# A change to a kernel

A Trainium2 kernel in raw Bass. Each change is traced through the code before it is run; then its result is given, and at the end why.

## The inputs

From the reference program:

~~~python
kernel_name = 'mk_hybrid_d1_jaxref_r4_0b1111'
~~~

The reference program's inputs, by name, type and shape:

~~~text
L0_attn_a_x: float32 [8, 512, 256]
L0_attn_a_Win: float32 [256, 512]
L0_attn_a_bin_: float32 [512]
L0_attn_a_Bp: float32 [512, 16]
L0_attn_a_Cp: float32 [16, 512]
L0_attn_a_Dp: float32 [512]
L0_attn_a_Wout: float32 [512, 256]
L0_attn_a_bout: float32 [256]
L0_attn_b_context: float32 [2, 512, 256]
L0_attn_b_Wqkvu: float32 [1024, 256]
L0_attn_b_bqkvu: float32 [1024]
L0_attn_b_Wout: float32 [256, 256]
L0_attn_b_bout: float32 [256]
L0_attn_b_theta: float32 [16, 1, 16]
L0_attn_b_ln_w: float32 [256]
L0_attn_b_ln_b: float32 [256]
L0_ffn_Wg: float32 [256, 8]
L0_ffn_bg: float32 [8]
L0_ffn_We: float32 [8, 256, 256]
L0_ffn_be: float32 [8, 256]
~~~

## The kernel

This version passes the check below. Parts that the changes do not touch are left out, as marked.

~~~python
from contextlib import ExitStack
import numpy as np
import concourse.bass as bass
from concourse import mybir
ALU = mybir.AluOpType
ACT = mybir.ActivationFunctionType
AX = mybir.AxisListType
F32 = mybir.dt.float32
F32R = mybir.dt.float32r
BF16 = mybir.dt.bfloat16
U32 = mybir.dt.uint32
I32 = mybir.dt.int32
P = 128
B, L, D = 8, 512, 256
T = L // P
KD = D // P
DI = 512
MI = DI // P
DS = 16
DH = 16
# ... lines 21 to 27 stand in the diff
LPAD = 16
DECAY = 0.9
EPS = 1e-5
SENTINEL = -3.0e38
TWO_PI_1, TWO_PI_2 = 6.28125, 0.0019350051879882812
TWO_PI_3 = float(2 * np.pi - TWO_PI_1 - TWO_PI_2)
# ... lines 34 to 36 left out
def columns(*widths):
    at, out = 0, {}
    for name, w in widths:
        out[name] = (at, at + w)
        at += w
    return out, at
CON, CON_W = columns(("ident", P), ("mask", P), ("pos", L), ("before", P), ("expert", NE), ("first", NE), ("lane", 1),
                     ("place", B * T), ("tile", TILES), ("sel2", 2))
PAR, PAR_W = columns(("bin", MI), ("dp", MI), ("bp", MI * DS), ("cp", MI * DS), ("bq", KD), ("bu", KD), ("theta", KD),
                     ("lnw", KD), ("lnb", KD), ("bg", NE), ("wg", KD * NE))
ROWS, ROWS_W = columns(("bkv", 2 * D), ("bout", D), ("bo", D))
def shape_constants():
    c = np.zeros((P, CON_W), np.float32)
    c[:, slice(*CON["ident"])] = np.eye(P)
    c[:, slice(*CON["mask"])] = np.kron(np.eye(P // DH), np.ones((DH, DH)))
    c[:, slice(*CON["pos"])] = np.arange(L)[None, :]
    c[0:2, slice(*CON["sel2"])] = [[0, 1], [1, -1]]
    c[:, slice(*CON["before"])] = np.triu(np.ones((P, P)), 1)
    c[:, slice(*CON["expert"])] = np.arange(NE)[None, :]
    c[:, slice(*CON["first"])] = np.arange(NE)[None, :] * ROOM * P
    c[:, slice(*CON["lane"])] = np.arange(P)[:, None]
    c[:, slice(*CON["place"])] = 2 * (np.arange(B * T)[None, :] * P + np.arange(P)[:, None]) + 1
    c[:, slice(*CON["tile"])] = np.arange(TILES)[None, :]
    return c
def build(nc, x, consts, params, win, wout, wqkvu, wo, we, be2, rows2, slots, chosen, out):
    with ExitStack() as ctx:
        def sb(name, shape, dt=F32):
            return ctx.enter_context(nc.sbuf_tensor(name, shape, dt))
        def sem(name):
            return ctx.enter_context(nc.semaphore(name))
        X = sb("X", [P, B * T, D])
        con, par = sb("con", [P, CON_W]), sb("par", [P, PAR_W])
        ident, head_mask, pos, expert, first_slot, lane, place, tile = (
            con[:, slice(*CON[n])] for n in ("ident", "mask", "pos", "expert", "first", "lane", "place", "tile"))
        sel2 = CON["sel2"][0]
        bin_s, dp_s, bq_s, bu_s, theta_s, lnw_s, lnb_s, bg_s, wg_s = (
            par[:, slice(*PAR[n])] for n in ("bin", "dp", "bq", "bu", "theta", "lnw", "lnb", "bg", "wg"))
        win_h, win_l = sb("win_h", [P, KD, DI], F32R), sb("win_l", [P, KD, DI], F32R)
        wq_h, wq_l = sb("wq_h", [P, KD, 4 * D], F32R), sb("wq_l", [P, KD, 4 * D], F32R)
        we_h, we_l = sb("we_h", [P, KD, NE * D], F32R), sb("we_l", [P, KD, NE * D], F32R)
        be_rows, rows = sb("be_rows", [2, NE * D], F32R), sb("rows", [2, ROWS_W], F32R)
        ones_f, ones2 = sb("ones_f", [2, P]), sb("ones2", [2, P], F32R)
        wout_s, wo_s = sb("wout_s", [P, MI, D]), sb("wo_s", [P, KD, D])
        bc_s, g_s = sb("bc_s", [P, MI * DS]), sb("g_s", [P, MI])
        decay, minus_half = sb("decay", [P, L]), sb("minus_half", [P, T])
        cosT, sinT = sb("cosT", [P, KD, L]), sb("sinT", [P, KD, L])
        cosN, sinN = sb("cosN", [P, T, D]), sb("sinN", [P, T, D])
        stats, mv = sb("stats", [P, T, 6]), sb("mv", [P, T, 2])
        veps, rstd = sb("veps", [P, T]), sb("rstd", [P, T])
        XN = sb("XN", [P, T, D])
        XH, XL = sb("XH", [P, KD, L], F32R), sb("XL", [P, KD, L], F32R)
        work = sb("work", [P, 12 * 1024])
        def part(k, n, w):
            return work[:, k * 1024:k * 1024 + n * w].rearrange("p (n w) -> p n w", n=n)
        XI, XG, SG = part(0, MI, L), part(2, MI, L), part(4, MI, L)
        Y = [part(6, MI, L), part(8, MI, L)]
        SQ, QC, QS = part(0, KD, L), part(1, KD, L), part(2, KD, L)
        KS, KC, KSN, V = part(3, T, D), part(4, T, D), part(5, T, D), part(6, T, D)
        KVM = part(7, 2 * KD, P)
# ... lines 96 to 104 stand in the diff
        be_raw = work[0:2, 10 * 1024:12 * 1024]
        wq_raw = [cosN[:].rearrange("p t d -> p (t d)"), sinN[:].rearrange("p t d -> p (t d)")]
        rows_raw = cosT[0:2, :, :].rearrange("p k l -> p (k l)")
        rstats, rmv = sb("rstats", [P, T, 6]), sb("rmv", [P, T, 2])
        rveps, rrstd = sb("rveps", [P, T]), sb("rrstd", [P, T])
        XNR = [sb(f"XNR{i}", [P, T, ROW]) for i in range(2)]
        XT = sb("XT", [P, KD, L])
        LGX, M8, MIX = sb("LGX", [P, T, LPAD]), sb("M8", [P, T, 8]), sb("MIX", [P, T, 8], U32)
        EI, GAP = sb("EI", [P, T, 2]), sb("GAP", [P, T])
        MASK, BOTH = sb("MASK", [P, T, 2, NE], BF16), sb("BOTH", [P, T, NE], BF16)
        POS, PICK, SLOT = sb("POS", [P, T, NE]), sb("PICK", [P, T, 2, NE]), sb("SLOT", [P, T, 2])
        IDX = [sb(f"IDX{i}", [P, 2 * T], U32) for i in range(2)]
        before, ones_b = sb("before", [P, P], BF16), sb("ones_b", [P, P], BF16)
        NEXT = sb("NEXT", [P, NE])
        PAD = sb("PAD", [P, ROW])
        PADI = sb("PADI", [P, NE], U32)
        CNT, NT, CI, ones_e = sb("CNT", [P, NE]), sb("NT", [P, NE]), sb("CI", [P, NE]), sb("ones_e", [P, NE])
# ... lines 122 to 133 stand in the diff
        ld_we = [sem("ld_we0"), sem("ld_we1")]
        fills_p, fills_v = sem("fills_p"), sem("fills_v")
        win_hi, win_lo, wq_hi, wq_lo, we_hi, we_lo = (
            sem(n) for n in ("win_hi", "win_lo", "wq_hi", "wq_lo", "we_hi", "we_lo"))
        rows_hi, rows_a, rows_done, bc_done, g_done = (sem(n) for n in ("rows_hi", "rows_a", "rows_done", "bc_done", "g_done"))
        before_done = sem("before_done")
        arg_step, arg_done, trig_done, trig_t, trig_n = (sem(n) for n in ("arg_step", "arg_done", "trig_done", "trig_t", "trig_n"))
        st_done, mv_done, rs_add, rs_done = sem("st_done"), sem("mv_done"), sem("rs_add"), sem("rs_done")
        xn_done, t_done, hi_done, lo_done = sem("xn_done"), sem("t_done"), sem("hi_done"), sem("lo_done")
        a_win, a_silu, a_xg, a_scan, a_y, a_out, a_x1 = (
            sem("a_" + n) for n in ("win", "silu", "xg", "scan", "y", "out", "x1"))
        r_st, r_mv, r_add, r_rs, r_xn, r_t, r_xt, r_logit, r_lg, r_m8, r_mi, r_ei, r_gap = (
            sem("r_" + n) for n in ("st", "mv", "add", "rs", "xn", "t", "xt", "logit", "lg", "m8", "mi", "ei", "gap"))
        r_mask, r_both, r_cols, r_row, r_rank, r_pos, r_next, r_pick, r_slot, r_idx = (
# ... lines 148 to 155 stand in the diff
        final1 = [sem(f"final{i}") for i in range(B)]
        b_kv, b_ks, b_v, b_kc, b_q, b_sq, b_qc, b_qs, b_u, b_ut, b_outer, b_kvm = (
            sem("b_" + n) for n in ("kv", "ks", "v", "kc", "q", "sq", "qc", "qs", "u", "ut", "outer", "kvm"))
        b_o, b_ost, b_omv, b_oadd, b_ors, b_on, b_ot, b_ona, b_z, b_out, b_x3 = (
            sem("b_" + n) for n in ("o", "ost", "omv", "oadd", "ors", "on", "ot", "ona", "z", "out", "x3"))
        stored = sem("stored")
        LN_A, LN_B = 0, 1
        def after_first(b):
            return not isinstance(b, int) or b > 0
        wait_value = [nc.vector.alloc_register("wait_value"), nc.gpsimd.alloc_register("wait_value")]
        def wait_apart(engine, semaphore, value):
            if not isinstance(value, int):
                engine.reg_mov(wait_value[engine is nc.gpsimd], value)
                value = wait_value[engine is nc.gpsimd]
            engine.wait_ge(fills_p if engine is nc.gpsimd else fills_v, 2)
            engine.wait_ge(semaphore, value)
        def mm3(pe, acc, pairs, more=False):
            n = len(pairs)
            for i, (ah, al, bh, bl) in enumerate(pairs):
                pe.matmul(acc, ah, bh, start=(i == 0), stop=False)
                pe.matmul(acc, ah, bl, start=False, stop=False)
                last = pe.matmul(acc, al, bh, start=False, stop=(i == n - 1 and not more))
            return last
        def row(name):
            return rows[:, slice(*ROWS[name])]
        def two_tiles(b, h):
            return X[:, bass.ds(b * T + 2 * h, 2), :]
# ... lines 183 to 186 left out
        def _(sp):
            xt = x.rearrange("b (t p) d -> p (b t) d", p=P)
            ot = out.rearrange("b (t p) d -> p (b t) d", p=P)
            sp.dma_start(X[:, 0:T, :], xt[:, 0:T, :]).then_inc(ld_x0, 16)
            sp.dma_start(con[:, :], consts).then_inc(ld_con, 16)
            sp.dma_start(par[:, :], params).then_inc(ld_par, 16)
            sp.dma_start(X[:, T:, :], xt[:, T:, :]).then_inc(ld_x, 16)
            sp.dma_start(wout_s[:], wout.rearrange("(m p) n -> p m n", p=P)).then_inc(ld_wout, 16)
            sp.dma_start(wo_s[:], wo.rearrange("(k p) n -> p k n", p=P)).then_inc(ld_wo, 16)
            for e in range(NE):
                if e >= 2:
                    sp.wait_ge(we_lo, e - 1)
                sp.dma_start(we_raw[e % 2], we.rearrange("(k p) n -> p k n", p=P)[:, :, e * D:(e + 1) * D]).then_inc(ld_we[e % 2], 16)
# ... lines 200 to 220 stand in the diff
                for parity in range(2):
                    sp.wait_ge(r_scattered[parity], 16 * 2 * T * (B // 2) * (f + 1))
                sp.wait_ge(padded, 16 * NE * (f + 1))
# ... lines 224 to 236 stand in the diff
            sp.wait_ge(stored, 16 * B)
        @block.tensor
        def _(pe):
            def transposes(b, p):
                q = p * B + b
                pe.wait_ge(xn_done, q + 1)
                if p or after_first(b):
                    pe.wait_ge(lo_done, q * KD)
                for c in range(KD):
                    for t in range(T):
                        last = pe.transpose(TB[c][:, t * P:(t + 1) * P], XN[:, t, c * P:(c + 1) * P], ident)
                    last.then_inc(t_done, 1)
            def win_products(b):
                pe.wait_ge(lo_done, b * KD + KD)
                for m in range(MI):
                    if after_first(b) or m >= 2:
                        pe.wait_ge(a_silu, b * MI + m - 1)
                    mm3(pe, GB[m % 2], [(win_h[:, k, m * P:(m + 1) * P], win_l[:, k, m * P:(m + 1) * P],
                                     XH[:, k, :], XL[:, k, :]) for k in range(KD)]).then_inc(a_win, 1)
            def wout_products(b, y, h):
                if h == 0:
                    pe.wait_ge(a_y, b * MI + MI)
                if after_first(b):
                    pe.wait_ge(a_x1, (b - 1) * 2 + h + 1)
                for t in (2 * h, 2 * h + 1):
                    acc = GB[4 + h][:, (t % 2) * D:(t % 2 + 1) * D]
                    for m in range(MI):
                        pe.matmul(acc, y[:, m, t * P:(t + 1) * P], wout_s[:, m, :], start=(m == 0), stop=False)
                    last = pe.matmul(acc, ones2[:, :], row("bout"), start=False, stop=True)
                last.then_inc(a_out, 1)
            def route_transposes(b, f, parity):
                r = f * B + b
                pe.wait_ge(r_xn, r + 1)
                if f or after_first(b):
                    pe.wait_ge(r_next, r)
                    pe.wait_ge(r_logit, r)
                for c in range(KD):
                    for t in range(T):
                        last = pe.transpose(GB[2 + c][:, t * P:(t + 1) * P], XNR[parity][:, t, c * P:(c + 1) * P], ident)
# ... lines 276 to 284 left out
            def route_ranks(b, f):
# ... lines 286 to 288 left out
                pe.matmul(GB[3][:, 0:T * NE], before[:, :], both, start=True, stop=False)
                for u in range(1, T):
                    pe.matmul(GB[3][:, u * NE:T * NE], ones_b[:, :], both[:, 0:(T - u) * NE], start=False, stop=(u == T - 1))
                for u in range(T):
                    last = pe.matmul(GB[3][:, T * NE:(T + 1) * NE], ones_b[:, :], both[:, u * NE:(u + 1) * NE],
# ... lines 294 to 318 left out
            with pe.Fori(0, (B - 4) // 2) as i:
                a_body(i * 2 + 1, 1, True, True, True)
                a_body(i * 2 + 2, 0, True, True, True)
            a_body(B - 3, 1, True, True, True)
            a_body(B - 2, 0, True, False, True)
            a_body(B - 1, 1, False, False, True)
# ... lines 325 to 370 stand in the diff
            pe.wait_ge(we_lo, B)
            pe.wait_ge(rows_done, 2)
            experts(0)
            pe.wait_ge(trig_done, 2 * KD)
            pe.wait_ge(e_lo, TILES // 2)
            for i, tab in enumerate((cosT, sinT)):
                if i:
                    pe.wait_ge(trig_n, 2)
                for t in range(T):
                    for c in range(KD):
                        last = pe.transpose(TB[t // 2][:, (t % 2) * D + c * P:(t % 2) * D + (c + 1) * P],
                                            tab[:, c, t * P:(t + 1) * P], ident)
# ... lines 383 to 385 left out
            def kv_products(b, tiles):
                for t in tiles:
# ... lines 388 to 390 left out
                    elif after_first(b):
                        pe.wait_ge(b_ut, (b - 1) * KD + t + 1)
                    mm3(pe, GB[t % 2], [(XH[:, k, t * P:(t + 1) * P], XL[:, k, t * P:(t + 1) * P],
                                         wq_h[:, k, D:3 * D], wq_l[:, k, D:3 * D]) for k in range(KD)], more=True)
                    pe.matmul(GB[t % 2], ones2[:, :], row("bkv"), start=False, stop=True).then_inc(b_kv, 1)
            def feature_products(b, first_col, done):
                for m in range(KD):
# ... lines 398 to 402 left out
                    mm3(pe, GB[m], [(wq_h[:, k, col:col + P], wq_l[:, k, col:col + P], XH[:, k, :], XL[:, k, :])
# ... lines 404 to 406 left out
            def u_products(b):
                feature_products(b, 3 * D, b_u)
# ... lines 409 to 420 left out
            def attend(b):
# ... lines 422 to 424 left out
                for h in range(2):
                    for t in (2 * h, 2 * h + 1):
                        for c in range(KD):
                            at = (t % 2) * D + c * P
# ... lines 429 to 470 left out
            pe.wait_ge(e_y, TILES)
# ... lines 472 to 494 left out
        def _(act):
            def high_part(b, p, free, count):
# ... lines 497 to 499 left out
                for c in range(KD):
                    act.wait_ge(t_done, q * KD + c + 1)
                    act.activation(XH[:, c, :], TB[c], ACT.Copy).then_inc(hi_done, 1)
# ... lines 503 to 506 left out
            def route_copies(b, f):
                for c in range(KD):
                    act.wait_ge(r_t, (f * B + b) * KD + c + 1)
                    act.activation(XT[:, c, :], GB[2 + c], ACT.Copy).then_inc(r_xt, 1)
            def route_columns(b, f, parity):
                act.wait_ge(r_gap, f * B + b + 1)
                act.activation(XNR[parity][:, :, R_DW], GAP[:, :], ACT.Tanh, scale=0.5)
                act.activation(XNR[parity][:, :, R_TO], place[:, bass.ds(b * T, T)], ACT.Copy).then_inc(r_cols, 1)
            def silu(b, m):
# ... lines 516 to 518 left out
                act.activation(XI[:, m, :], GB[m % 2], ACT.Silu, bias=bin_s[:, m:m + 1]).then_inc(a_silu, 1)
            def scaled(b, m):
                act.wait_ge(a_silu, b * MI + m + 1)
                act.mul(XG[:, m, :], XI[:, m, :], g_s[:, m:m + 1]).then_inc(a_xg, 1)
# ... lines 523 to 528 left out
            def we_high(e, ring, count):
                act.wait_ge(ld_we[ring], count * 16)
                act.activation(we_h[:, :, bass.ds(e * D, D)], we_raw[ring], ACT.Copy).then_inc(we_hi, 1)
# ... lines 532 to 542 left out
            act.activation(win_h[:], win_raw, ACT.Copy).then_inc(win_hi, 1)
# ... lines 544 to 548 left out
            act.activation(rows[:, :], rows_raw, ACT.Copy).then_inc(rows_hi, 1)
            act.wait_ge(fills_p, 2)
            act.activation(ones2[:, :], ones_f[:, :], ACT.Copy).then_inc(rows_hi, 1)
            act.wait_ge(ld_con, 16)
            act.activation(before[:, :], con[:, slice(*CON["before"])], ACT.Copy).then_inc(before_done, 1)
            high_part(1, LN_A, a_win, MI)
            for k in range(KD):
                act.wait_ge(ld_wq[k], 16)
                act.activation(wq_h[:, k, :], wq_raw[k], ACT.Copy).then_inc(wq_hi, 1)
            a_body(0, 0, True, True, False, 1)
            with act.Fori(0, (B - 4) // 2) as i:
# ... lines 560 to 563 left out
            a_body(B - 1, 1, False, False, True, B // 2)
            route_copies(B - 1, 0)
            route_columns(B - 1, 0, 1)
            act.wait_ge(ld_be, 16)
            act.activation(be_rows[:, :], be_raw, ACT.Copy).then_inc(rows_hi, 1)
            act.wait_ge(arg_done, 1)
# ... lines 570 to 602 stand in the diff
                for h in range(2):
                    act.wait_ge(trig_t, 2 * i + h + 1)
                    act.activation(tab[:, 2 * h:2 * h + 2, :], bank2(TB[h]), ACT.Copy).then_inc(trig_n, 1)
            def kv_parts(b, tiles):
                for t in tiles:
                    act.wait_ge(b_kv, b * T + t + 1)
                    if after_first(b):
                        act.wait_ge(b_kc, b * 4)
                        act.wait_ge(b_outer, b)
                    act.activation(KS[:, t, :], GB[t % 2][:, 0:D], ACT.Silu).then_inc(b_ks, 1)
                    act.activation(V[:, t, :], GB[t % 2][:, D:2 * D], ACT.Copy).then_inc(b_v, 1)
            def q_part(b):
                for m in range(KD):
                    act.wait_ge(b_q, b * KD + m + 1)
                    if after_first(b):
                        act.wait_ge(b_qc, b * KD)
                        act.wait_ge(b_qs, b * KD)
                    act.activation(SQ[:, m, :], GB[m], ACT.Silu, bias=bq_s[:, m:m + 1]).then_inc(b_sq, 1)
            def u_part(b):
                for m in range(KD):
                    act.wait_ge(b_u, b * KD + m + 1)
                    if after_first(b):
                        act.wait_ge(b_z, b * KD)
                    act.activation(UT[:, m, :], GB[m], ACT.Identity, bias=bu_s[:, m:m + 1]).then_inc(b_ut, 1)
            def affine(b):
                for c in range(KD):
                    act.wait_ge(b_ot, b * KD + c + 1)
                    if after_first(b):
                        act.wait_ge(b_z, b * KD)
                    act.activation(ONA[:, c, :], TB[c], ACT.Identity, scale=lnw_s[:, c:c + 1],
# ... lines 633 to 662 left out
        def _(pool):
# ... lines 664 to 675 left out
            def scatter(b, f, parity):
# ... lines 677 to 681 left out
                for t in range(T):
                    for k in range(2):
                        j = 2 * t + k
                        pool.indirect_dma_start(out=slots, out_offset=bass.IndirectOffsetOnAxis(ap=IDX[parity][:, j:j + 1], axis=0),
                                                in_=XNR[parity][:, t, :], in_offset=None).then_inc(r_scattered[parity], 16)
            def we_low(e, ring):
                pool.wait_ge(we_hi, e + 1)
                cols = bass.ds(e * D, D)
                pool.tensor_tensor(we_l[:, :, cols], we_raw[ring], we_h[:, :, cols].bitcast(F32), ALU.subtract).then_inc(we_lo, 1)
            def pad_slots(f):
                pool.wait_ge(pad_idx, f + 1)
                for e in range(NE):
                    pool.indirect_dma_start(out=slots, out_offset=bass.IndirectOffsetOnAxis(ap=PADI[:, e:e + 1], axis=0),
                                            in_=PAD[:, :], in_offset=None).then_inc(padded, 16)
# ... lines 696 to 714 left out
            pool.memset(PAD[:, R_E1:R_E1 + 1], -1.0).then_inc(fills_p, 1)
            pool.memset(PAD[:, R_TO:R_TO + 1], NOWHERE).then_inc(fills_p, 1)
            pool.wait_ge(fills_p, 7)
            pool.dma_start(slots[NE * ROOM * P:, :].rearrange("(n p) w -> p n w", p=P),
                           PAD[:, :].unsqueeze(1).to_broadcast([P, NE, ROW])).then_inc(spare, 16)
# ... lines 720 to 723 left out
            a_body(1, 1, True, False, True)
            a_body(2, 0, True, True, True)
            with pool.Fori(1, (B - 4) // 2) as i:
                a_body(i * 2 + 1, 1, True, True, True)
                a_body(i * 2 + 2, 0, True, True, True)
            a_body(B - 3, 1, True, True, False)
# ... lines 730 to 749 stand in the diff
                pool.dma_start(X[:, bass.ds(b * T, T), :], by_choice[1][:, bass.ds(b * T, T), :], accum_op=ALU.add).then_inc(added1[b % 2], 16)
            def add_second(b):
                pool.wait_ge(added1[b % 2], (b // 2 + 1) * 16)
                if b >= 2:
                    pool.wait_ge(added2[b % 2], (b // 2) * 16)
                pool.dma_start(X[:, bass.ds(b * T, T), :], by_choice[0][:, bass.ds(b * T, T), :], accum_op=ALU.add).then_inc(added2[b % 2], 16)
            def q_parts(b):
                for c in range(KD):
                    pool.wait_ge(b_sq, b * KD + c + 1)
                    if after_first(b):
# ... lines 760 to 805 left out
        def _(dve):
# ... lines 807 to 826 left out
            def low_part(b, p):
                q = p * B + b
                for c in range(KD):
                    dve.wait_ge(hi_done, q * KD + c + 1)
                    dve.tensor_tensor(XL[:, c, :], TB[c], XH[:, c, :].bitcast(F32), ALU.subtract).then_inc(lo_done, 1)
# ... lines 832 to 848 left out
            def a_residual(b):
                for h in range(2):
                    dve.wait_ge(a_out, b * 2 + h + 1)
                    dve.tensor_tensor(two_tiles(b, h), bank2(GB[4 + h]), two_tiles(b, h), ALU.add).then_inc(a_x1, 1)
# ... lines 853 to 862 left out
            def route_normalise(b, f, parity):
# ... lines 864 to 867 left out
                for t in range(T):
                    last = dve.tensor_scalar(XNR[parity][:, t, 0:D], X[:, bass.ds(b * T + t, 1), :].squeeze(1), rmv[:, t, 0:1],
                                             rrstd[:, t:t + 1], ALU.subtract, ALU.mult)
                last.then_inc(r_xn, 1)
            def route_choice(b, f):
                r = f * B + b
                dve.wait_ge(r_logit, r + 1)
                dve.tensor_tensor(LGX[:, :, 0:NE], GB[2][:, 0:T * NE].rearrange("p (t e) -> p t e", t=T),
# ... lines 876 to 884 left out
                if f or after_first(b):
                    dve.wait_ge(r_cols, r)
                dve.tensor_tensor(GAP[:, :], M8[:, :, 0], M8[:, :, 1], ALU.subtract).then_inc(r_gap, 1)
# ... lines 888 to 890 left out
                dve.tensor_tensor(MASK[:], expert.unsqueeze(1).unsqueeze(1).to_broadcast([P, T, 2, NE]),
                                  EI[:].unsqueeze(3).to_broadcast([P, T, 2, NE]), ALU.is_equal).then_inc(r_mask, 1)
                dve.wait_ge(r_mask, r + 1)
                dve.tensor_tensor(BOTH[:], MASK[:, :, 0, :], MASK[:, :, 1, :], ALU.add).then_inc(r_both, 1)
            def route_slots(b, f, parity):
                r = f * B + b
                dve.wait_ge(r_rank, r + 1)
                if after_first(b):
                    dve.wait_ge(r_next, r)
                elif f:
                    dve.wait_ge(tab_done, 1)
                dve.tensor_tensor(POS[:], GB[3][:, 0:T * NE].rearrange("p (t e) -> p t e", t=T),
                                  NEXT[:, :].unsqueeze(1).to_broadcast([P, T, NE]), ALU.add).then_inc(r_pos, 1)
                dve.wait_ge(r_pos, r + 1)
                dve.tensor_tensor(NEXT[:, :], NEXT[:, :], GB[3][:, T * NE:(T + 1) * NE], ALU.add).then_inc(r_next, 1)
                dve.tensor_tensor(PICK[:], MASK[:], POS[:].unsqueeze(2).to_broadcast([P, T, 2, NE]), ALU.mult).then_inc(r_pick, 1)
                dve.wait_ge(r_pick, r + 1)
                dve.tensor_reduce(SLOT[:], PICK[:], AX.X, ALU.add).then_inc(r_slot, 1)
                dve.wait_ge(r_cols, r + 1)
                dve.tensor_scalar(XNR[parity][:, :, R_W2], XNR[parity][:, :, R_DW], -0.5, 0.5, ALU.mult, ALU.add)
# ... lines 911 to 918 stand in the diff
                    dve.wait_ge(tab_step, steps[0])
                dve.wait_ge(r_next, (f + 1) * B)
                dve.tensor_scalar(PADI[:, :], NEXT[:, :], lane, None, ALU.add).then_inc(pad_idx, 1)
                step(dve.tensor_tensor(CNT[:, :], NEXT[:, :], first_slot, ALU.subtract))
                step(dve.tensor_scalar(CNT[:, :], CNT[:, :], float(P - 1), 1.0 / P, ALU.add, ALU.mult))
                step(dve.tensor_scalar(CNT[:, :], CNT[:, :], 0.5 / P - 0.5, ROUND, ALU.add, ALU.add))
                step(dve.tensor_scalar(NT[:, :], CNT[:, :], -ROUND, None, ALU.add))
                step(dve.tensor_tensor_scan(CI[:, :], ones_e[:, :], NT[:, :], 0.0, ALU.mult, ALU.add))
                step(dve.tensor_tensor(CMP, tile.unsqueeze(2).to_broadcast([P, TILES, NE]),
                                       CI[:, :].unsqueeze(1).to_broadcast([P, TILES, NE]), ALU.is_ge))
                step(dve.tensor_reduce(ET[:, :], CMP, AX.X, ALU.add))
                step(dve.tensor_tensor(CMP, CMP, NT[:, :].unsqueeze(1).to_broadcast([P, TILES, NE]), ALU.mult))
                step(dve.tensor_reduce(SKIP[:, :], CMP, AX.X, ALU.add))
                step(dve.tensor_tensor(RT[:, :], tile, SKIP[:, :], ALU.subtract))
                step(dve.scalar_tensor_tensor(out=RT[:, :], in0=ET[:, :], scalar=float(ROOM), in1=RT[:, :],
                                              op0=ALU.mult, op1=ALU.add))
                step(dve.tensor_scalar(EC[:, :], ET[:, :], float(NE - 1), None, ALU.min))
# ... lines 936 to 948 stand in the diff
            def a_body(b, parity, has1, has2, has3, routes):
                if routes:
                    route_moments(b - 1, 0)
                if has2:
                    normalise(b + 2, LN_A)
                if has1:
                    channels(b + 1, Y[1 - parity], (lambda: route_normalise(b - 1, 0, 1 - parity)) if routes else None)
                elif routes:
# ... lines 957 to 978 left out
            dve.tensor_tensor(bc_s[:, :], par[:, slice(*PAR["bp"])], par[:, slice(*PAR["cp"])], ALU.mult).then_inc(bc_done, 1)
            normalise(0, LN_A)
            dve.wait_ge(win_hi, 1)
            dve.tensor_tensor(win_l[:], win_raw, win_h[:].bitcast(F32), ALU.subtract).then_inc(win_lo, 1)
# ... lines 983 to 999 left out
            for k in range(KD):
                dve.wait_ge(wq_hi, k + 1)
                dve.tensor_tensor(wq_l[:, k, :], wq_raw[k], wq_h[:, k, :].bitcast(F32), ALU.subtract).then_inc(wq_lo, 1)
# ... lines 1003 to 1005 left out
            with dve.Fori(0, (B - 4) // 2) as i:
# ... lines 1007 to 1012 left out
            split_rows(1, be_rows, be_raw)
            def trig_arguments():
                steps = [0]
                def step(ins):
                    steps[0] += 1
                    ins.then_inc(arg_step, 1)
                def settle():
                    dve.wait_ge(arg_step, steps[0])
                for c in range(KD):
                    step(dve.tensor_scalar(th[:, c, :], pos, theta_s[:, c:c + 1], None, ALU.mult))
                settle()
                step(dve.tensor_scalar(whole[:, 0:KD, :], th, INV_TWO_PI, ROUND, ALU.mult, ALU.add))
                step(dve.tensor_scalar(turn[:, KD:, :], th, INV_TWO_PI, 0.25, ALU.mult, ALU.add))
                settle()
                step(dve.tensor_scalar(whole[:, KD:, :], turn[:, KD:, :], ROUND, None, ALU.add))
                settle()
                step(dve.tensor_scalar(whole, whole, -ROUND, None, ALU.add))
                settle()
                for s in range(2):
                    mine = slice(s * KD, (s + 1) * KD)
                    for i, of_2pi in enumerate((TWO_PI_1, TWO_PI_2, TWO_PI_3)):
                        step(dve.scalar_tensor_tensor(out=turn[:, mine, :], in0=whole[:, mine, :], scalar=-of_2pi,
                                                      in1=th if i == 0 else turn[:, mine, :], op0=ALU.mult, op1=ALU.add))
                        settle()
                step(dve.tensor_scalar(turn[:, KD:, :], turn[:, KD:, :], float(np.pi / 2), None, ALU.add))
# ... lines 1038 to 1075 stand in the diff
                if after_first(b):
                    dve.wait_ge(b_outer, b)
                for part_, tab in ((KC, cosN), (KSN, sinN)):
                    dve.tensor_tensor(part_[:, 2 * h:2 * h + 2, :], KS[:, 2 * h:2 * h + 2, :], tab[:, 2 * h:2 * h + 2, :],
                                      ALU.mult).then_inc(b_kc, 1)
            def q_parts(b):
                for c in range(KD):
                    dve.wait_ge(b_sq, b * KD + c + 1)
                    if after_first(b):
                        dve.wait_ge(b_o, b * 2)
                    dve.tensor_tensor(QC[:, c, :], SQ[:, c, :], cosT[:, c, :], ALU.mult).then_inc(b_qc, 1)
            def masked_sums(b):
                dve.wait_ge(b_outer, b + 1)
                if after_first(b):
                    dve.wait_ge(b_o, b * 2)
                dve.tensor_tensor(KVM, GB[5].rearrange("p (g n) -> p g n", g=2 * KD),
                                  head_mask.unsqueeze(1).to_broadcast([P, 2 * KD, P]), ALU.mult).then_inc(b_kvm, 1)
            def out_moments(b):
                for t in range(T):
                    if t % 2 == 0:
                        dve.wait_ge(b_o, b * 2 + t // 2 + 1)
                    last = dve.bn_stats(ostats[:, t, :], GB[4 + t // 2][:, (t % 2) * D:(t % 2 + 1) * D])
# ... lines 1098 to 1102 left out
            def out_normalise(b):
                dve.wait_ge(b_ors, b + 1)
                if after_first(b):
                    dve.wait_ge(b_ot, b * KD)
                for t in range(T):
                    last = dve.tensor_scalar(ON[:, t, :], GB[4 + t // 2][:, (t % 2) * D:(t % 2 + 1) * D], omv[:, t, 0:1],
                                             orstd[:, t:t + 1], ALU.subtract, ALU.mult)
                last.then_inc(b_on, 1)
            def gated(b):
                for c in range(KD):
                    dve.wait_ge(b_ona, b * KD + c + 1)
                    dve.wait_ge(b_ut, b * KD + c + 1)
                    if c == 0 and after_first(b):
                        dve.wait_ge(b_out, b * 2)
                    dve.tensor_tensor(ZT[:, c, :], UT[:, c, :], ONA[:, c, :], ALU.mult).then_inc(b_z, 1)
            def b_residual(b):
                for h in range(2):
                    dve.wait_ge(b_out, b * 2 + h + 1)
                    dve.tensor_tensor(two_tiles(b, h), bank2(GB[4 + h]), two_tiles(b, h), ALU.add).then_inc(b_x3, 1)
# ... lines 1122 to 1167 left out
def kernel(**inputs):
# ... lines 1169 to 1201 left out
    chosen = nc.dram_tensor("chosen", (2 * B * L, D), F32, kind="Internal").ap()
# ... lines 1203 to 1205 left out
~~~

## The check

Each version is built for the chip and then run in the instruction-level simulator with its race detector on. The run must end, and the outputs must be finite and agree with the reference within bounds. A version can fail by a data race, a semaphore race, a deadlock, NaN or inf, wrong values, a read of memory that it has not written, or a refusal by the build. The simulator fills memory that was never written with NaN and refuses most reads of bytes that still belong to an earlier tile.

## Change 1, to the kernel above

~~~diff
--- before.py
+++ after.py
@@ -21,7 +21,9 @@
 NE = 8
 ROOM = B * L // P + 1
 TILES = 2 * B * T + NE
-QUADS = TILES // 4
+AT_ONCE = 8
+PAIRS = AT_ONCE // 2
+ROUNDS = TILES // AT_ONCE
 ROW = 260
 R_W2, R_DW, R_E1, R_TO = D, D + 1, D + 2, D + 3
 NOWHERE = 1.0e6
@@ -96,9 +98,9 @@
         ON, ONA, UT, ZT = part(8, T, D), part(9, KD, L), part(10, KD, L), part(11, KD, L)
         ostats, omv = sb("ostats", [P, T, 6]), sb("omv", [P, T, 2])
         oveps, orstd = sb("oveps", [P, T]), sb("orstd", [P, T])
-        XR = work[:, 0:4 * ROW].rearrange("p (s w) -> p s w", s=4)
-        YO = part(2, 4, D)
-        EXH, EXL = [XH[:, i, :] for i in range(2)], [XL[:, i, :] for i in range(2)]
+        XR = work[:, 0:AT_ONCE * ROW].rearrange("p (s w) -> p s w", s=AT_ONCE)
+        YO = part(3, AT_ONCE, D)
+        EXH, EXL = ([whole_[:, i, :] for whole_ in parts for i in range(KD)] for parts in ((XH, win_h), (XL, win_l)))
         th, whole, turn = part(5, KD, L), part(6, 2 * KD, L), part(8, 2 * KD, L)
         we_raw = [part(10, KD, D), work[:, 10752:11264].rearrange("p (k d) -> p k d", k=KD)]
         win_raw = part(11, KD, DI)
@@ -122,12 +124,13 @@
         CMP = work[:, 4096:4096 + TILES * NE].rearrange("p (t e) -> p t e", e=NE)
         ET, SKIP, RT = sb("ET", [P, TILES]), sb("SKIP", [P, TILES]), sb("RT", [P, TILES])
         EC = sb("EC", [P, TILES])
-        RP_f, EP_f = sb("RP_f", [1, TILES // 2]), sb("EP_f", [1, QUADS])
-        RP, EP = sb("RP", [1, TILES // 2], I32), sb("EP", [1, QUADS], I32)
-        IND, GW, DEST = sb("IND", [P, 4]), sb("GW", [P, 4]), sb("DEST", [P, 4], U32)
+        RP_f, EP_f = sb("RP_f", [1, TILES // 2]), sb("EP_f", [1, ROUNDS])
+        RP, EP = sb("RP", [1, TILES // 2], I32), sb("EP", [1, ROUNDS], I32)
+        IND, GW, DEST = sb("IND", [P, AT_ONCE]), sb("GW", [P, AT_ONCE]), sb("DEST", [P, AT_ONCE], U32)
         ps = ctx.enter_context(nc.psum_tensor("ps", [P, 8, 512], F32))
         TB = [ps[:, 0, :], ps[:, 1, :]]
         GB = [ps[:, 2 + i, :] for i in range(6)]
+        ET4 = [TB[0], TB[1], GB[4], GB[5]]
         ld_con, ld_par, ld_x0, ld_x, ld_win, ld_wout = (sem("ld_" + n) for n in ("con", "par", "x0", "x", "win", "wout"))
         ld_wq = [sem("ld_wq0"), sem("ld_wq1")]
         ld_wo, ld_be, ld_rows = (sem("ld_" + n) for n in ("wo", "be", "rows"))
@@ -148,8 +151,8 @@
             sem("r_" + n) for n in ("mask", "both", "cols", "row", "rank", "pos", "next", "pick", "slot", "idx"))
         r_scattered = [sem("r_scattered0"), sem("r_scattered1")]
         tab_step, tab_done, pad_idx, padded, spare = (sem(n) for n in ("tab_step", "tab_done", "pad_idx", "padded", "spare"))
-        e_row = [sem(f"e_row{i}") for i in range(4)]
-        e_sent = [sem(f"e_sent{i}") for i in range(4)]
+        e_row = [sem(f"e_row{i}") for i in range(AT_ONCE)]
+        e_sent = [sem(f"e_sent{i}") for i in range(AT_ONCE)]
         e_t, e_hi, e_lo, e_mm, e_ind, e_gate1, e_gate, e_y = (
             sem("e_" + n) for n in ("t", "hi", "lo", "mm", "ind", "gate1", "gate", "y"))
         added1, added2 = ([sem(f"added{k}_{i}") for i in range(2)] for k in (1, 2))
@@ -200,21 +203,21 @@
             sp.wait_ge(we_lo, NE)
             sp.dma_start(be_raw, be2).then_inc(ld_be, 16)
             pairs_read = sp.alloc_register("pairs_read")
-            def quad_rows(i, f):
-                q = f * QUADS + i
-                for u in range(2):
-                    two = sp.value_load(RP[0:1, bass.ds(i * 2 + u, 1)], min_val=0, max_val=(1 << 18) - 1)
-                    before_this = f or after_first(i)
-                    if before_this:
-                        sp.reg_mov(pairs_read, q * 2 + u - 1)
+            def round_rows(i, f):
+                g = f * ROUNDS + i
+                for j in range(PAIRS):
+                    two = sp.value_load(RP[0:1, bass.ds(i * PAIRS + j, 1)], min_val=0, max_val=(1 << 18) - 1)
+                    used = f or after_first(i)
+                    if used:
+                        sp.reg_mov(pairs_read, (g - 1) * PAIRS + j + 1)
                     for v in range(2):
-                        s = 2 * u + v
                         first = sp.snap(nc.s_assert_within(((two >> 9) if v else two) & 511, 0, NE * ROOM + NE - 1,
                                                            skip_runtime_bounds_check_because="the table has no other tiles") * P)
-                        if before_this:
+                        if used:
                             sp.wait_ge(tab_done, f + 1)
                             sp.wait_ge(e_t, pairs_read)
                             sp.wait_ge(e_gate, pairs_read)
+                        s = 2 * j + v
                         sp.dma_start(XR[:, s, :], slots[bass.ds(first, P), :]).then_inc(e_row[s], 16)
             for f in range(2):
                 sp.wait_ge(tab_done, f + 1)
@@ -224,13 +227,13 @@
                 if f == 0:
                     sp.wait_ge(spare, 16)
                     sp.wait_ge(a_y, B * MI)
-                    quad_rows(0, 0)
-                    with sp.Fori(1, QUADS) as i:
-                        quad_rows(i, 0)
+                    round_rows(0, 0)
+                    with sp.Fori(1, ROUNDS) as i:
+                        round_rows(i, 0)
                 else:
                     sp.wait_ge(b_z, B * KD)
-                    with sp.Fori(0, QUADS) as i:
-                        quad_rows(i, 1)
+                    with sp.Fori(0, ROUNDS) as i:
+                        round_rows(i, 1)
             for b in range(B):
                 sp.wait_ge(final1[b], 32)
                 sp.dma_start(ot[:, b * T:(b + 1) * T, :], X[:, b * T:(b + 1) * T, :]).then_inc(stored, 16)
@@ -325,46 +328,48 @@
             route_transposes(B - 1, 0, 1)
             route_logits(B - 1, 0)
             route_ranks(B - 1, 0)
-            def slot_transposes(q, parity):
+            def slot_transposes(g, j):
                 for v in range(2):
-                    pe.wait_ge(e_row[2 * parity + v], (q >> 1) * 16 + 16)
-                if not isinstance(q, int) or q >= 2:
-                    pe.wait_ge(e_lo, q - 1)
+                    pe.wait_ge(e_row[2 * j + v], g * 16 + 16)
+                if after_first(g):
+                    pe.wait_ge(e_lo, (g - 1) * PAIRS + j + 1)
                 for v in range(2):
                     for c in range(KD):
                         at = (v * KD + c) * P
-                        last = pe.transpose(TB[parity][:, at:at + P], XR[:, 2 * parity + v, c * P:(c + 1) * P], ident)
+                        last = pe.transpose(ET4[j][:, at:at + P], XR[:, 2 * j + v, c * P:(c + 1) * P], ident)
                 last.then_inc(e_t, 1)
-            def slot_products(q, parity, choices):
-                pe.wait_ge(e_lo, q + 1)
+            def slot_products(g, j, choices):
+                pe.wait_ge(e_lo, g * PAIRS + j + 1)
+                if after_first(g):
+                    pe.wait_ge(e_y, (g - 1) * AT_ONCE + 2 * j + 2)
                 for v in range(2):
-                    s = 2 * parity + v
-                    if not isinstance(q, int) or q >= 2:
-                        pe.wait_ge(e_y, q * 2 + v - 3)
-                    first = pe.snap(((choices >> (3 * s)) & 7) * D, min_val=0, max_val=(NE - 1) * D)
+                    out_ = GB[j][:, v * D:(v + 1) * D]
+                    first = pe.snap(((choices >> (3 * (2 * j + v))) & 7) * D, min_val=0, max_val=(NE - 1) * D)
                     for k in range(KD):
                         at = (v * KD + k) * P
-                        high, low = EXH[parity][:, at:at + P], EXL[parity][:, at:at + P]
-                        pe.matmul(GB[s][:, 0:D], high, we_h[:, k, bass.ds(first, D)], start=(k == 0), stop=False)
-                        pe.matmul(GB[s][:, 0:D], high, we_l[:, k, bass.ds(first, D)], start=False, stop=False)
-                        pe.matmul(GB[s][:, 0:D], low, we_h[:, k, bass.ds(first, D)], start=False, stop=False)
-                    pe.matmul(GB[s][:, 0:D], ones2[:, :], be_rows[:, bass.ds(first, D)], start=False, stop=True).then_inc(e_mm, 1)
-            def quad(i, f, more):
-                q = (f * QUADS + i) * 2
-                choices = pe.value_load(EP[0:1, bass.ds(i, 1)], min_val=0, max_val=4095)
-                slot_transposes(q + 1, 1)
-                slot_products(q, 0, choices)
-                if more:
-                    slot_transposes(q + 2, 0)
-                slot_products(q + 1, 1, choices)
+                        high, low = EXH[j][:, at:at + P], EXL[j][:, at:at + P]
+                        pe.matmul(out_, high, we_h[:, k, bass.ds(first, D)], start=(k == 0), stop=False)
+                        pe.matmul(out_, high, we_l[:, k, bass.ds(first, D)], start=False, stop=False)
+                        pe.matmul(out_, low, we_h[:, k, bass.ds(first, D)], start=False, stop=False)
+                    pe.matmul(out_, ones2[:, :], be_rows[:, bass.ds(first, D)], start=False, stop=True).then_inc(e_mm, 1)
+            def round_(i, f, more):
+                g = f * ROUNDS + i
+                choices = pe.value_load(EP[0:1, bass.ds(i, 1)], min_val=0, max_val=(1 << 3 * AT_ONCE) - 1)
+                for j in range(PAIRS):
+                    if j + 2 < PAIRS:
+                        slot_transposes(g, j + 2)
+                    elif more:
+                        slot_transposes(g + 1, j + 2 - PAIRS)
+                    slot_products(g, j, choices)
             def experts(f):
                 pe.wait_ge(tab_done, f + 1)
                 pe.wait_ge(r_next, (f + 1) * B)
-                slot_transposes(f * QUADS * 2, 0)
-                quad(0, f, True)
-                with pe.Fori(1, QUADS - 1) as i:
-                    quad(i, f, True)
-                quad(QUADS - 1, f, False)
+                slot_transposes(f * ROUNDS, 0)
+                slot_transposes(f * ROUNDS, 1)
+                round_(0, f, True)
+                with pe.Fori(1, ROUNDS - 1) as i:
+                    round_(i, f, True)
+                round_(ROUNDS - 1, f, False)
             pe.wait_ge(a_silu, B * MI)
             pe.wait_ge(lo_done, B * KD)
             pe.wait_ge(a_x1, B * 2)
@@ -570,33 +575,35 @@
             for s, tab in enumerate((sinT, cosT)):
                 for c in range(KD):
                     act.activation(tab[:, c, :], turn[:, s * KD + c, :], ACT.Sin).then_inc(trig_done, 1)
-            def slot_high(q, parity):
-                act.wait_ge(e_t, q + 1)
-                if not isinstance(q, int) or q >= 2:
-                    act.wait_ge(e_mm, q * 2 - 2)
-                act.activation(EXH[parity], TB[parity], ACT.Copy).then_inc(e_hi, 1)
-            def slot_outputs(q, parity):
+            def slot_high(g, j):
+                act.wait_ge(e_t, g * PAIRS + j + 1)
+                if after_first(g):
+                    act.wait_ge(e_mm, (g - 1) * AT_ONCE + 2 * j + 2)
+                act.activation(EXH[j], ET4[j], ACT.Copy).then_inc(e_hi, 1)
+            def slot_outputs(g, j):
                 for v in range(2):
-                    s, n = 2 * parity + v, q * 2 + v
-                    act.wait_ge(e_mm, n + 1)
+                    s = 2 * j + v
+                    act.wait_ge(e_mm, g * AT_ONCE + s + 1)
                     if v == 0:
-                        act.wait_ge(e_gate, q + 1)
-                    if not isinstance(q, int) or q >= 2:
-                        act.wait_ge(e_sent[s], (q >> 1) * 16)
-                    act.mul(YO[:, s, :], GB[s][:, 0:D], GW[:, s:s + 1]).then_inc(e_y, 1)
-            def quad(i, f, more):
-                q = (f * QUADS + i) * 2
-                slot_high(q + 1, 1)
-                slot_outputs(q, 0)
-                if more:
-                    slot_high(q + 2, 0)
-                slot_outputs(q + 1, 1)
+                        act.wait_ge(e_gate, g * PAIRS + j + 1)
+                    if after_first(g):
+                        act.wait_ge(e_sent[s], g * 16)
+                    act.mul(YO[:, s, :], GB[j][:, v * D:(v + 1) * D], GW[:, s:s + 1]).then_inc(e_y, 1)
+            def round_(i, f, more):
+                g = f * ROUNDS + i
+                for j in range(PAIRS):
+                    if j + 2 < PAIRS:
+                        slot_high(g, j + 2)
+                    elif more:
+                        slot_high(g + 1, j + 2 - PAIRS)
+                    slot_outputs(g, j)
             def experts(f):
-                slot_high(f * QUADS * 2, 0)
-                quad(0, f, True)
-                with act.Fori(1, QUADS - 1) as i:
-                    quad(i, f, True)
-                quad(QUADS - 1, f, False)
+                slot_high(f * ROUNDS, 0)
+                slot_high(f * ROUNDS, 1)
+                round_(0, f, True)
+                with act.Fori(1, ROUNDS - 1) as i:
+                    round_(i, f, True)
+                round_(ROUNDS - 1, f, False)
             experts(0)
             act.wait_ge(wq_lo, 2)
             for i, tab in enumerate((cosN, sinN)):
@@ -730,20 +737,17 @@
             a_body(B - 2, 0, True, True, False)
             a_body(B - 1, 1, True, True, False)
             finish_routing(0)
-            def send(q, parity):
-                for v in range(2):
-                    s = 2 * parity + v
-                    wait_apart(pool, e_y, q * 2 + v + 1)
-                    pool.indirect_dma_start(out=chosen, out_offset=bass.IndirectOffsetOnAxis(ap=DEST[:, s:s + 1], axis=0),
-                                            in_=YO[:, s, :], in_offset=None, bounds_check=2 * B * L - 1,
-                                            oob_is_err=False).then_inc(e_sent[s], 16)
+            def send(g, s):
+                wait_apart(pool, e_y, g * AT_ONCE + s + 1)
+                pool.indirect_dma_start(out=chosen, out_offset=bass.IndirectOffsetOnAxis(ap=DEST[:, s:s + 1], axis=0),
+                                        in_=YO[:, s, :], in_offset=None, bounds_check=2 * B * L - 1,
+                                        oob_is_err=False).then_inc(e_sent[s], 16)
             def experts(f):
-                with pool.Fori(0, QUADS) as i:
-                    q = (i + f * QUADS) * 2
-                    send(q, 0)
-                    send(q + 1, 1)
-                for s in range(4):
-                    pool.wait_ge(e_sent[s], 16 * QUADS * (f + 1))
+                with pool.Fori(0, ROUNDS) as i:
+                    for s in range(AT_ONCE):
+                        send(i + f * ROUNDS, s)
+                for s in range(AT_ONCE):
+                    pool.wait_ge(e_sent[s], 16 * ROUNDS * (f + 1))
             experts(0)
             by_choice = chosen.rearrange("(t p k) d -> k p t d", p=P, k=2)
             def add_first(b):
@@ -911,8 +915,9 @@
                 dve.tensor_copy(XNR[parity][:, :, R_E1], EI[:, :, 0])
                 dve.wait_ge(r_slot, r + 1)
                 dve.tensor_copy(IDX[parity][:, :], SLOT[:].rearrange("p t k -> p (t k)")).then_inc(r_idx, 1)
+            TABLE_STEPS = 12 + AT_ONCE
             def tile_table(f):
-                steps = [f * 16]
+                steps = [f * TABLE_STEPS]
                 def step(ins):
                     steps[0] += 1
                     ins.then_inc(tab_step, 1)
@@ -936,13 +941,13 @@
                 two = RT[0:1, :].rearrange("p (n v) -> p n v", v=2)
                 step(dve.scalar_tensor_tensor(out=RP_f[:, :], in0=two[:, :, 1], scalar=512.0, in1=two[:, :, 0],
                                               op0=ALU.mult, op1=ALU.add))
-                four = EC[0:1, :].rearrange("p (n v) -> p n v", v=4)
-                step(dve.scalar_tensor_tensor(out=EP_f[:, :], in0=four[:, :, 3], scalar=8.0, in1=four[:, :, 2],
+                each = EC[0:1, :].rearrange("p (n v) -> p n v", v=AT_ONCE)
+                step(dve.scalar_tensor_tensor(out=EP_f[:, :], in0=each[:, :, AT_ONCE - 1], scalar=8.0, in1=each[:, :, AT_ONCE - 2],
                                               op0=ALU.mult, op1=ALU.add))
-                for v in (1, 0):
-                    step(dve.scalar_tensor_tensor(out=EP_f[:, :], in0=EP_f[:, :], scalar=8.0, in1=four[:, :, v],
+                for v in range(AT_ONCE - 3, -1, -1):
+                    step(dve.scalar_tensor_tensor(out=EP_f[:, :], in0=EP_f[:, :], scalar=8.0, in1=each[:, :, v],
                                                   op0=ALU.mult, op1=ALU.add))
-                assert steps[0] == (f + 1) * 16
+                assert steps[0] == (f + 1) * TABLE_STEPS
                 dve.tensor_copy(NEXT[:, :], first_slot)
                 dve.tensor_copy(RP[:, :], RP_f[:, :])
                 dve.tensor_copy(EP[:, :], EP_f[:, :]).then_inc(tab_done, 1)
@@ -1038,38 +1043,41 @@
                 settle()
                 dve.tensor_scalar(turn, turn, PI_BELOW, -PI_BELOW, ALU.min, ALU.max).then_inc(arg_done, 1)
             trig_arguments()
-            def slot_gates(q, i, parity):
-                two = slice(2 * parity, 2 * parity + 2)
+            def slot_gates(g, i, j):
+                two = slice(2 * j, 2 * j + 2)
+                q = g * PAIRS + j
                 for v in range(2):
-                    dve.wait_ge(e_row[2 * parity + v], (q >> 1) * 16 + 16)
-                if not isinstance(q, int) or q >= 2:
-                    dve.wait_ge(e_y, q * 2 - 2)
+                    dve.wait_ge(e_row[2 * j + v], g * 16 + 16)
+                if after_first(g):
+                    dve.wait_ge(e_y, (g - 1) * AT_ONCE + 2 * j + 2)
                     for v in range(2):
-                        dve.wait_ge(e_sent[2 * parity + v], (q >> 1) * 16)
-                dve.tensor_tensor(IND[:, two], XR[:, two, R_E1], EC[:, bass.ds(i * 4 + 2 * parity, 2)], ALU.is_equal).then_inc(e_ind, 1)
+                        dve.wait_ge(e_sent[2 * j + v], g * 16)
+                dve.tensor_tensor(IND[:, two], XR[:, two, R_E1], EC[:, bass.ds(i * AT_ONCE + 2 * j, 2)], ALU.is_equal).then_inc(e_ind, 1)
                 dve.wait_ge(e_ind, q + 1)
                 dve.tensor_tensor(DEST[:, two], XR[:, two, R_TO], IND[:, two], ALU.subtract)
                 dve.tensor_tensor(GW[:, two], XR[:, two, R_DW], IND[:, two], ALU.mult).then_inc(e_gate1, 1)
                 dve.wait_ge(e_gate1, q + 1)
                 dve.tensor_tensor(GW[:, two], GW[:, two], XR[:, two, R_W2], ALU.add).then_inc(e_gate, 1)
-            def slot_low(q, parity):
-                dve.wait_ge(e_hi, q + 1)
-                dve.tensor_tensor(EXL[parity], TB[parity], EXH[parity].bitcast(F32), ALU.subtract).then_inc(e_lo, 1)
-            def quad(i, f, more):
-                q = (f * QUADS + i) * 2
-                slot_low(q + 1, 1)
-                slot_gates(q + 1, i, 1)
-                if more:
-                    slot_low(q + 2, 0)
-                    slot_gates(q + 2, i + 1, 0)
+            def slot_low(g, j):
+                dve.wait_ge(e_hi, g * PAIRS + j + 1)
+                dve.tensor_tensor(EXL[j], ET4[j], EXH[j].bitcast(F32), ALU.subtract).then_inc(e_lo, 1)
+            def slots_ahead(g, i, j):
+                slot_low(g, j)
+                slot_gates(g, i, j)
+            def round_(i, f, more):
+                g = f * ROUNDS + i
+                for j in range(PAIRS):
+                    if j + 2 < PAIRS:
+                        slots_ahead(g, i, j + 2)
+                    elif more:
+                        slots_ahead(g + 1, i + 1, j + 2 - PAIRS)
             def experts(f):
-                q = f * QUADS * 2
-                slot_low(q, 0)
-                slot_gates(q, 0, 0)
-                quad(0, f, True)
-                with dve.Fori(1, QUADS - 1) as i:
-                    quad(i, f, True)
-                quad(QUADS - 1, f, False)
+                slots_ahead(f * ROUNDS, 0, 0)
+                slots_ahead(f * ROUNDS, 0, 1)
+                round_(0, f, True)
+                with dve.Fori(1, ROUNDS - 1) as i:
+                    round_(i, f, True)
+                round_(ROUNDS - 1, f, False)
             experts(0)
             def k_parts(b, h):
                 dve.wait_ge(b_ks, b * T + 2 * h + 2)
~~~

### Trace

1. Hunks in order.
 - Constants: QUADS (18) becomes AT_ONCE=8, PAIRS=4, ROUNDS=72/8=9.
 - `work` views: XR is 8 rows of 260; YO moves to `part(3, AT_ONCE, D)`; EXH/EXL gain win_h/win_l.
 - RP/EP/IND/GW/DEST are resized; ET4 = TB[0], TB[1], GB[4], GB[5].
 - e_row and e_sent grow to 8 each.
 - SP: `round_rows`, using e_t, e_gate, e_row.
 - PE: `slot_transposes` into ET4[j]; `slot_products` into halves of GB[j]; e_mm per half.
 - ACT: `slot_high`, `slot_outputs`. Pool: `send(g, s)`.
 - DVE: TABLE_STEPS=20, the EP packing, `slot_gates`, `slot_low`.

2. Words of `work`. XR covers 0..2080, YO 3072..5120, CMP 4096..4672, th 5120..6144. Does CMP collide with YO? CMP is written and read in `tile_table`, before `.then_inc(tab_done, 1)`. YO is written by ACT after e_mm, which follows PE's `pe.wait_ge(tab_done, f + 1)`. They are ordered. YO ends exactly where th begins, so `trig_arguments` on DVE, before experts, does not touch it.

3. Does XR or YO overwrite phase A data? XI is 0..2048, XG 2048..4096, SG 4096..6144. XR is loaded only after `sp.wait_ge(a_y, B * MI)`, and YO depends on e_row through e_t and e_mm. a_y is the last product of the channel chain; the lines of its operands are left out, but PE's last y reads come after it and use Y at 6144 and up. For f=1, SP waits `b_z, B * KD`, after the reads of SQ, QC and QS.

4. YO now lies over KS and KC rather than QS. Could phase B write KS while the last sends still read YO? Pool ends experts(0) with `pool.wait_ge(e_sent[s], 16 * ROUNDS * (f + 1))`, and only then issues `add_first`. KS for batch 0 needs b_kv, which needs the normalised X after those adds. The line joining normalise to added2 is left out; the data flow makes it necessary. No fault is shown here.

5. win_h and win_l as scratch: shape [P, 512] F32R each, like XH and XL. The last reads are the win matmuls. PE passes `pe.wait_ge(a_silu, B * MI)` before its experts work, and ACT writes EXH[2] only after e_t >= 3. DVE writes EXL[2] after e_hi. No later use of win_h is printed. This closes.

6. Table. The old total was 16 with two loop steps; the new loop has v=5..0, six steps, giving 20 = 12 + 8, so the assert holds. EP packs eight 3-bit fields: the maximum is 2^24-1, exact in fp32. `1 << 3 * AT_ONCE` parses as 1<<24. EC splits 72 into 9 by 8. RP has 36 entries, and `i * PAIRS + j` reaches 35.

7. Counts. Rounds give e_t, e_hi, e_lo and e_gate 4 each, e_mm and e_y 8 each, e_row[s] and e_sent[s] 16 each.
 - g=0, j=0: PE waits e_row[0], e_row[1] >= 16 and e_lo >= 1 for products.
 - g=4, j=1: transposes wait e_lo >= 14, products e_lo >= 18 and e_y >= 28, SP e_t and e_gate >= 14.
 - g=8, j=3: e_lo >= 36, e_mm up to 72, e_y up to 72. The later `e_lo, TILES // 2` is 36.
 - f=1 starts at g=9: e_row >= 160, e_lo >= 33 for reuse. These agree.

8. Is there a cycle? PE runs T0 T1, then T2 P0 T3 P1 T'0 P2 T'1 P3. ACT runs H0 H1, then H2 O0 H3 O1 H'0 O2 H'1 O3. DVE runs pairs 0 1 2 3 0'. T'0 needs SP's next load of slots 0 and 1, which needs e_t and e_gate of pair 0 only. H'0 needs P0 (e_mm >= 2). DVE's gate 0' needs O0 and O1 of slots 0 and 1 and their sends, all issued before H'0 on ACT. P2 needs only low 2, which DVE did before 0'. No cycle appears.

9. Reuse of GB[4], GB[5] as transpose banks. In f=0 PE waits `a_x1, B * 2`, so DVE has read them. In f=1 PE waits `r_next, (f + 1) * B`, which follows the second residual and routing. ACT reads ET4[j] first, DVE after e_hi, PE writes after e_lo. Those banks have one user at a time.

10. Now GB[j] for j=0..3. `out_ = GB[j][:, v * D:(v + 1) * D]` puts both halves into one 2 KiB bank: columns 0..255 for v=0, 256..511 for v=1. Before, each slot had its own bank: `GB[s][:, 0:D]`. The increment is still per half: `...start=False, stop=True).then_inc(e_mm, 1)`. Is the v=1 `start=True` harmful to accumulation? It clears bits of the bank, but the v=0 group has already stopped; data stay. That closes.

11. Does ACT read a half while PE writes the other? Take g=0, j=0. PE does seven matmuls for v=0; the last raises e_mm to 1. PE then goes to v=1 with no wait between: the e_y wait stands above `for v in range(2)`, and is absent for g=0. It issues seven matmuls into GB[0] columns 256..511, raising e_mm to 2. ACT, with v=0, does `act.wait_ge(e_mm, g * AT_ONCE + s + 1)`, that is >= 1, then e_gate >= 1, then `act.mul(YO[:, s, :], GB[j][:, v * D:(v + 1) * D], ...)` reading bank GB[0] columns 0..255 over all 128 partitions. Nothing holds that read until e_mm is 2, and nothing holds PE's v=1 matmuls until e_y is 1.

12. Are the disjoint columns a defence? The Trainium skill (PSUM) says TensorE writing and ScalarE reading one bank × quadrant at once raise `PSUM_COLLISION`, disjoint columns included, and that guarding must be by bank. So the pair is unordered and conflicts. Could another wait order it by chance? ACT reaches O0 after H2, which needs only e_t >= 3, signalled by T2 before P0; e_gate 1 comes from DVE after low 0 and gates 0, independent of P0. So ACT can be waiting there while P0 runs. The same holds for every j and every g.

13. How do other shared banks signal in the printed code? `wout_products` writes two halves and does `last.then_inc(a_out, 1)` once per bank, and `kv_products` once per bank. The change is the printed place where a reader is released mid-bank.

14. The rest. Pool's `send` waits e_y g*8+s+1, in ACT's output order; DEST precedes e_gate, on which ACT waits before e_y. GW is overwritten only after e_y of the old pair. SBUF growth is tens of bytes. More snapped registers are live-range questions that the Trainium skill does not settle.

15. Weighing: addressing, counts and slot reuse hold. The one fault is PE's v=1 write against ACT's v=0 read in bank GB[j], unordered from the first pair of round 0 on. It would be met before any value is compared. The forecast is a data race as a PSUM bank conflict; the remaining doubt is whether the detector works per bank or per byte.

Verdict before the run: it fails with a data race (chance of passing: 21 in 100).

### Result

The version failed with a data race.

~~~text
PsumBankConflict: PSUM bank conflict (core 0): Activation READ(ps) and the earlier PE WRITE(ps) both use PSUM bank 2, partitions 0-31, and nothing orders them: the earlier instruction is PE instruction #633 and engine Activation is only synchronized with PE instructions through #627.
Prior Instruction I-1291 :  PE Matmult out=[dt.float32@ps_set+1280:[[4096, 128], [1, 256]]] in=[dt.float32r@we_h_set:R[PE_tmp_1285][[4096, 128], [1, 256]], dt.float32r@XL_set+384:[[1024, 128], [1, 128]]] start_tensor_calc=False stop_tensor_calc=False tile_size=(128, 128) tile_position=(0, 0) 
Current Instruction I-4368 : ACT Activation wait:S[e_gate]>=1 out=[dt.float32@work_set+3072:[[12288, 128], [1, 256]]] in=[dt.float32@ps_set+1024:[[4096, 128], [1, 256]], 0, dt.float32@GW_set:[[8, 128], [1, 1]], 0] func=ActivationFunctionType.Identity  update:S[e_y]++1
~~~

## Trying a fix

Step 11: in bank 2, `GB[0]`, Activation I-4368 reads `ps_set+1024` (v=0), ordered only through PE #627, while PE #633 (I-1291) writes `ps_set+1280` (v=1). The `e_mm` wait in `slot_outputs` must cover both halves; PE then needs no stall between them.

~~~diff
--- before.py
+++ after.py
@@ -584,5 +584,5 @@
                 for v in range(2):
                     s = 2 * j + v
-                    act.wait_ge(e_mm, g * AT_ONCE + s + 1)
+                    act.wait_ge(e_mm, g * AT_ONCE + 2 * j + 2)
                     if v == 0:
                         act.wait_ge(e_gate, g * PAIRS + j + 1)
~~~

Both reads of `GB[j]` now follow the pair's last matmul, and the next round's writes already wait for `e_y` of both halves. PE issues the two halves with no ACT wait between them, so the larger count adds no cycle. Counts and scratch reuse were traced without a fault. The remaining risk is a second conflict hidden by this early stop, chiefly where left-out lines hand over PSUM banks or `work` between phases. Chance of passing: 83 in 100.

The patched version passed the check.

The run confirms that waiting for both halves is enough for this check; the patched version was not run on a chip. The patch cures the fault: ACT now reads a bank of `GB[j]` only after the pair's last matmul. It gives up ACT's output of the first half during PE's second half, an overlap that one shared bank forbids anyway. The paired layout and the eight slots per round stay. No printed line shows another place to mend.

## Why change 1 failed

The Trainium skill's PSUM page decides the case: accesses by two engines to one bank and quadrant have to be ordered, disjoint columns included.

Before the change each slot had its own bank, `GB[s][:, 0:D]`, so releasing ACT after one slot's last matmul was safe while PE went on to the next.

A chip is exposed too, wherever the two accesses overlap in time: the skill page gives `PSUM_COLLISION` and mostly wrong data for the colliding reads (not run).

The trace in hindsight. The forecast was right, by the right cause. Steps 11 and 12 decided it. The result settles step 15's doubt: for these two engines' accesses to PSUM the checker goes by bank and quadrant, not by byte.

False steps:
- Step 1, "RP/EP/IND/GW/DEST are resized": RP keeps TILES // 2 = 36.
- Step 5, "shape [P, 512] F32R each": `win_h` and `win_l` are declared [P, KD, DI], like `XH` and `XL` at [P, KD, L]; only the slices used as EXH and EXL are [P, 512].
- Step 8, "needs O0 and O1": gate 0' waits `e_y` >= 2 in round 1, which is pair 0's O0 alone. The sends it also waits for are issued by Pool, so they are not "issued before H'0 on ACT".
- Step 8, "P2 needs only low 2": this holds in round 0; from round 1 on, `slot_products` also waits for `e_y` of the same pair in the round before. ACT issues those outputs in the round before, so no cycle follows.
- Step 14, "SBUF growth is tens of bytes": per partition IND, GW and DEST add 48 bytes and EP_f and EP drop 72, so those tiles shrink by 24.

Steps 3, 4 and 9 leaned partly on left-out lines. The patched version supports their closures in the simulator only.

To carry over. When a change packs two accumulation groups into one PSUM bank, check that each read of one group's result is ordered, before or after, against the other group's matmuls wherever the two touch the same 32-partition quadrant of that bank. Disjoint columns give no protection between TensorE and a reader on another engine. Releasing the reader only after the last matmul into the bank is one way; holding the second group until the first has been read is another.
